# A change to a kernel

A Trainium2 kernel in Tile for eight cores. Each change is traced through the code before it is run; then its result is given, and at the end why.

## The inputs

From the reference program:

~~~python
kernel_name = 'mk_adj_ffn_d2_adj_r2_d70efe'
~~~

The reference program's inputs, by name, type and shape, before any split over the cores:

~~~text
x: bfloat16 [128, 64, 128]
adj: bfloat16 [64, 64]
L0_gnn_w1_loop: bfloat16 [128, 128]
L0_gnn_w1_neigh: bfloat16 [128, 128]
L0_gnn_b1: bfloat16 [128]
L0_gnn_w2_loop: bfloat16 [128, 128]
L0_gnn_w2_neigh: bfloat16 [128, 128]
L0_gnn_b2: bfloat16 [128]
L0_ffn_gate_w: bfloat16 [128, 8]
L0_ffn_gate_b: bfloat16 [8]
L0_ffn_W1: bfloat16 [8, 128, 256]
L0_ffn_b1: bfloat16 [8, 256]
L0_ffn_W2: bfloat16 [8, 256, 128]
L0_ffn_b2: bfloat16 [8, 128]
L1_gnn_W1: bfloat16 [128, 128]
L1_gnn_b1: bfloat16 [128]
L1_gnn_W2: bfloat16 [128, 128]
L1_gnn_b2: bfloat16 [128]
L1_ffn_Wr: bfloat16 [128, 8]
L1_ffn_br: bfloat16 [8]
L1_ffn_W1: bfloat16 [8, 128, 256]
L1_ffn_b1: bfloat16 [8, 256]
L1_ffn_W2: bfloat16 [8, 256, 128]
L1_ffn_b2: bfloat16 [8, 128]
L1_ffn_gamma: bfloat16 [128]
L1_ffn_beta: bfloat16 [128]
~~~

## The kernel

This version passes the check below. Parts that the changes do not touch are left out, as marked.

~~~python
import concourse.bass as bass
from concourse import mybir
F32=mybir.dt.float32; BF=mybir.dt.bfloat16
ALU=mybir.AluOpType; ACT=mybir.ActivationFunctionType; AX=mybir.AxisListType
N=64
FGRID=(64,64)
def prep(tc, nc, pool, psum, ab, ident):
    V=nc.vector
    T=lambda shape,name,dt=F32: pool.tile(shape,dt,name=name)
    I64=ident[0:64,0:64]
    mh=T([64,1],'mh'); nc.gpsimd.memset(mh[:],-0.5)
    a=T([64,64],'a'); V.tensor_copy(out=a[:],in_=ab[:])
    pt=psum.tile([64,128],F32,name='eu',bufs=1)
    nc.tensor.matmul(pt[:,0:64],lhsT=a[:],rhs=I64,start=True,stop=True)
    s2=T([64,64],'s2'); V.tensor_tensor(out=s2[:],in0=pt[:,0:64],in1=a[:],op=ALU.add)
    ad=T([64,64],'ad'); V.tensor_tensor(out=ad[:],in0=a[:],in1=I64,op=ALU.mult)
    V.tensor_tensor(out=ad[:],in0=s2[:],in1=ad[:],op=ALU.subtract)
    deg=T([64,1],'deg'); V.tensor_reduce(out=deg[:],in_=ad[:],axis=AX.X,op=ALU.add)
    pos=T([64,1],'pos'); V.tensor_scalar(out=pos[:],in0=deg[:],scalar1=0.0,scalar2=None,op0=ALU.is_gt)
    V.tensor_scalar(out=deg[:],in0=deg[:],scalar1=1e-30,scalar2=None,op0=ALU.max)
    dis=T([64,1],'dis'); nc.gpsimd.tensor_tensor(out=dis[:],in0=deg[:],in1=mh[:],op=ALU.pow)
    V.tensor_tensor(out=dis[:],in0=dis[:],in1=pos[:],op=ALU.mult)
    pt2=psum.tile([64,128],F32,name='eu',bufs=1)
    nc.tensor.matmul(pt2[:,0:64],lhsT=dis[:,0:1].to_broadcast([64,64]),rhs=I64,start=True,stop=True)
    hd=T([64,1],'hd'); V.tensor_scalar(out=hd[:],in0=dis[:],scalar1=-0.5,scalar2=None,op0=ALU.mult)
    V.tensor_scalar(out=pos[:],in0=pos[:],scalar1=1.0,scalar2=None,op0=ALU.subtract)
    s3=T([64,64],'s3'); V.scalar_tensor_tensor(out=s3[:],in0=s2[:],scalar=hd[:,0:1],in1=pt2[:,0:64],op0=ALU.mult,op1=ALU.mult)
    B=T([64,64],'B')
    V.scalar_tensor_tensor(out=B[:],in0=I64,scalar=pos[:,0:1],in1=s3[:],op0=ALU.mult,op1=ALU.add)
    return B,mh
def lanczos(tc, nc, pool, psum, pre, ident, with_grid, nst):
    V=nc.vector
    def ttr(out,a,b,acc,scale=1.0):
        return V.tensor_tensor_reduce(out=out,in0=a,in1=b,scale=scale,scalar=0.0,op0=ALU.mult,op1=ALU.add,accum_out=acc)
    T=lambda shape,name,dt=F32: pool.tile(shape,dt,name=name)
# ... lines 36 to 38 left out
    LAG=3
    FD,FP=FGRID
    FG=FD+FP
    c8=T([64,1],'c8'); bnd=T([64,1],'bnd'); hp=T([64,1],'hp'); nhp=T([64,1],'nhp'); nX=T([64,FG],'nX')
    if with_grid:
        on64=T([64,64],'on64'); nc.gpsimd.memset(on64[:],1.0)
        qr=T([64,1],'qr'); nc.gpsimd.memset(qr[:],0.25)
        X=T([64,FG],'X'); nc.gpsimd.iota(X[:],pattern=[[1,FG]],base=0,channel_multiplier=FG-1,allow_small_or_imprecise_dtypes=True)
        frow=T([64,2],'frow'); jf=T([64,64],'jf'); n2=T([64,64],'n2_')
        pn=psum.tile([64,128],F32,name='pd',bufs=1)
# ... lines 49 to 66 left out
    AL=T([64,64],'AL')
    KA=T([64,64],'KA')
    IS=T([64,64],'IS')
    SG=T([64,64],'SG')
    RB=T([64,65,65],'RB')
    V.memset(RB[:,0:2],0.0); V.memset(RB[:,1,0:1],1.0)
    V.tensor_copy(out=RB[:,1,64:65],in_=ident[0:64,0:1])
    p0=pool.tile([64,FG],F32,name='p0'); nc.gpsimd.memset(p0[:],0.0)
    p1=pool.tile([64,FG],F32,name='p1'); nc.gpsimd.memset(p1[:],1.0)
# ... lines 76 to 78 left out
    def g_dx(j):
        if not with_grid or not 0<=j<64: return
        dx=pool.tile([64,FG],F32,name='dx',bufs=3)
        nc.scalar.activation(out=dx[:],in_=nX[:],func=ACT.Identity,scale=IS[:,j:j+1],bias=KA[:,j:j+1])
        for k,(e,lo,hi,tg) in enumerate(parts): dxs[k,j]=dx[:,lo:hi]
    def g_mul(k,j,e=None):
        if not with_grid or not 0<=j<64: return
        e_,lo,hi,tg=parts[k]
        e=e or e_
        t=pool.tile([64,hi-lo],F32,name='t'+tg,bufs=2)
        o=e.tensor_tensor(out=t[:],in0=dxs[k,j],in1=state[k][0],op=ALU.mult)
        ts[k,j]=t
        return o
    def g_sub(k,j,e=None):
# ... lines 93 to 96 left out
        pn=pool.tile([64,hi-lo],F32,name='p'+tg,bufs=4)
        e.tensor_tensor(out=pn[:],in0=ts[k,j][:],in1=pp,op=ALU.subtract)
        if j%16==15 and j<63:
            o=[]
            for src in (pn[:],pc):
                a_=pool.tile([64,hi-lo],F32,name='p'+tg,bufs=4)
# ... lines 103 to 107 left out
    ET=mybir.EngineType
    M=B; Ms={}
    with tc.manual_schedule(engines={ET.PE,ET.DVE,ET.Activation,ET.Pool}):
      for j in range(nst):
        last=j==nst-1
        Ub=psum.tile([64,1024],F32,name='eU',bufs=1); U=Ub[:,448:513]
# ... lines 114 to 118 left out
        jk=pool.tile([64,64],F32,name='jk',bufs=2)
        ttr(jk[:],R[:,0:64],R[:,0:64],SG[:,j:j+1])
        V.reciprocal(out=isg,in_=SG[:,j:j+1])
        bound(j)
        g_sub(0,j-3-LAG)
        if not last:
            Ri=pool.tile([64,65],F32,name='Ri',bufs=2)
            ri_=nc.scalar.activation(out=Ri[:],in_=R,func=ACT.Copy,scale=isg) if j else V.tensor_scalar(out=Ri[:],in0=R,scalar1=isg,scalar2=None,op0=ALU.mult)
        g_dx(j-1-LAG)
        jk2=pool.tile([64,64],F32,name='jk2',bufs=2)
# ... lines 129 to 132 left out
        if not last:
            W=pool.tile([64,65],F32,name='W',bufs=2)
            V.scalar_tensor_tensor(out=W[:],in0=U,scalar=isg,in1=Rp,op0=ALU.mult,op1=ALU.subtract)
            td_=g_mul(0,j-2-LAG)
            if td_ is not None: tc.add_manual_dep(td_.ins,ri_.ins.name,mybir.DependencyInfo(mybir.DependencyClass.Sync,mybir.DependencyReason.DATA),reason='one wait for both')
            V.scalar_tensor_tensor(out=Rn,in0=Ri[:],scalar=al,in1=W[:],op0=ALU.mult,op1=ALU.subtract,reverse1=True)
        if j<(61 if with_grid else nst-1):
            B=M
            T1=pool.tile([64,64],F32,name='T1',bufs=2)
            nc.scalar.activation(out=T1[:],in_=R[:,0:64],func=ACT.Copy,scale=W[:,64:65])
            T2=pool.tile([64,64],F32,name='T2',bufs=2)
            nc.scalar.activation(out=T2[:],in_=Rn[:,0:64],func=ACT.Copy,scale=rc)
            M1=pool.tile([64,64],F32,name='M1',bufs=2)
            nc.gpsimd.tensor_tensor(out=M1[:],in0=M[:],in1=T1[:],op=ALU.subtract)
            Mn=pool.tile([64,64],F32,name='M',bufs=3)
            nc.gpsimd.tensor_tensor(out=Mn[:],in0=M1[:],in1=T2[:],op=ALU.subtract)
            M=Mn
# ... lines 150 to 154 left out
        V.tensor_copy(out=isq[:],in_=four(SG))
# ... lines 156 to 164 left out
def signs_phase(tc, nc, pool, psum, L, ident):
    V=nc.vector; T=L['T']; RB=L['RB']; SG=L['SG']
    hf=T([64,32],'hf'); nc.gpsimd.memset(hf[:],0.5)
    sq=T([64,32],'sq'); nc.gpsimd.tensor_tensor(out=sq[:],in0=SG[:,0:32],in1=hf[:],op=ALU.pow)
    SP=T([64,32],'SP'); V.memset(SP[:],1.0)
    C=pool.tile([64,32],F32,name='C',bufs=2); V.tensor_copy(out=C[:],in_=RB[:,1:33,64])
    for j in range(1,32):
        pr=psum.tile([64,32],F32,name='lu',bufs=2)
        nc.tensor.matmul(pr[:],lhsT=ident[0:64,j:j+1].to_broadcast([64,64]),rhs=C[:],start=True,stop=True)
        q=pool.tile([64,1],F32,name='lq',bufs=2)
        V.tensor_scalar(out=q[:],in0=pr[:,j:j+1],scalar1=SP[:,j-1:j],scalar2=0.0,op0=ALU.mult,op1=ALU.is_ge)
        t=pool.tile([64,1],F32,name='lt',bufs=2)
        V.tensor_scalar(out=t[:],in0=q[:],scalar1=-2.0,scalar2=1.0,op0=ALU.mult,op1=ALU.add)
        V.tensor_tensor(out=SP[:,j:j+1],in0=t[:],in1=SP[:,j-1:j],op=ALU.mult)
        if j==31: break
        dg=pool.tile([64,1],F32,name='ldg',bufs=2)
        V.scalar_tensor_tensor(out=dg[:],in0=sq[:,j:j+1],scalar=SP[:,j:j+1],in1=pr[:,j:j+1],op0=ALU.mult,op1=ALU.subtract,reverse1=True)
        rc=pool.tile([64,1],F32,name='lrc',bufs=2); V.reciprocal(out=rc[:],in_=dg[:])
        lc=pool.tile([64,1],F32,name='llc',bufs=2); V.tensor_tensor(out=lc[:],in0=C[:,j:j+1],in1=rc[:],op=ALU.mult)
        Cn=pool.tile([64,32],F32,name='C',bufs=2)
        V.scalar_tensor_tensor(out=Cn[:],in0=pr[:],scalar=lc[:,0:1],in1=C[:],op0=ALU.mult,op1=ALU.subtract,reverse1=True)
        C=Cn
    return SP
def vectors_phase(tc, nc, pool, psum, L, ident):
    V=nc.vector; T=L['T']; ttr=L['ttr']; I64=L['I64']; FG=L['FG']; FD=L['FD']; h=L['h']; W=FG-1
    KA=L['KA']; IS=L['IS']; SG=L['SG']; RB=L['RB']; nX=L['nX']; mh=L['mh']
# ... lines 191 to 196 left out
    XO=T([64,W],'XO'); nc.gpsimd.tensor_scalar(out=XO[:],in0=nX[:,0:W],scalar1=-1.0,scalar2=off[:,0:1],op0=ALU.mult,op1=ALU.add)
# ... lines 198 to 204 left out
    PH=T([64,10,2,8,2],'PH')
    nc.gpsimd.memset(PH[:,0:2],0.0)
    nc.gpsimd.memset(PH[:,0,:,:,0],1.0); nc.gpsimd.memset(PH[:,1,:,:,1],1.0)
    ST=T([64,8,2,2],'ST'); nc.gpsimd.memset(ST[:],0.0); nc.gpsimd.memset(ST[:,0,:,1],1.0)
    P=T([64,FG],'P'); V.tensor_copy(out=P[:,0:FD],in_=L['P'][0]); nc.gpsimd.tensor_copy(out=P[:,FD:FG],in_=L['P'][1])
# ... lines 210 to 214 left out
    V.tensor_tensor(out=d1[:],in0=d1[:],in1=nch[:],op=ALU.add)
    rd=T([64,W],'rd'); V.reciprocal(out=rd[:],in_=d1[:])
    fr=T([64,W],'fr'); V.tensor_tensor(out=fr[:],in0=P[:,0:W],in1=ch[:],op=ALU.mult)
    V.tensor_tensor(out=fr[:],in0=fr[:],in1=rd[:],op=ALU.mult)
    V.scalar_tensor_tensor(out=fr[:],in0=fr[:],scalar=h[:,0:1],in1=XO[:],op0=ALU.mult,op1=ALU.add)
    V.tensor_tensor(out=fr[:],in0=fr[:],in1=ch[:],op=ALU.mult)
    v8=T([64,8],'v8'); V.max(out=v8[:],in_=fr[:])
    cnt=T([64,1],'cnt'); V.tensor_reduce(out=cnt[:],in_=ch[:],axis=AX.X,op=ALU.add)
    pc=psum.tile([64,1],F32,name='vp',bufs=2)
# ... lines 224 to 226 left out
    V.tensor_tensor(out=rk[:],in0=rk[:],in1=nz8[:],op=ALU.mult)
    V.tensor_scalar(out=rk[:],in0=rk[:],scalar1=-1.0,scalar2=None,op0=ALU.add)
    E=T([64,8,64],'E')
    V.tensor_tensor(out=E[:],in0=rk[:].unsqueeze(2).to_broadcast([64,8,64]),in1=ik[:].unsqueeze(1).to_broadcast([64,8,64]),op=ALU.is_equal)
    pl=psum.tile([64,1],F32,name='vp',bufs=2)
# ... lines 232 to 235 left out
    V.scalar_tensor_tensor(out=D2f[:,0],in0=IS[:],scalar=lam[:,0:1],in1=KA[:],op0=ALU.mult,op1=ALU.subtract)
    V.scalar_tensor_tensor(out=D2f[:,1],in0=IS[:,::-1],scalar=lam[:,0:1],in1=KA[:,::-1],op0=ALU.mult,op1=ALU.subtract)
    l8=T([64,1],'l8'); s8=T([64,1],'s8'); EX=T([64,4,64],'EX')
    V.tensor_scalar(out=l8[:],in0=lam[:],scalar1=lam[:,0:1],scalar2=L['c8'][:,0:1],op0=ALU.mult,op1=ALU.mult)
    V.tensor_scalar(out=l8[:],in0=l8[:],scalar1=10.4,scalar2=-1.0,op0=ALU.min,op1=ALU.mult)
    nc.scalar.activation(out=s8[:],in_=l8[:],func=ACT.Exp)
    nc.scalar.activation(out=EX[:],in_=iq[:],func=ACT.Exp,scale=l8[:,0:1])
    SF=EX[:,0]; SFR=EX[:,1]; SI=EX[:,2]; SIR=EX[:,3]
    for i in range(8):
        t=pool.tile([64,2,8,2],F32,name='vt',bufs=2)
        V.tensor_tensor(out=t[:],in0=D2[:,:,:,i].unsqueeze(3).to_broadcast([64,2,8,2]),in1=PH[:,i+1],op=ALU.mult)
        V.tensor_tensor(out=PH[:,i+2],in0=t[:],in1=PH[:,i],op=ALU.subtract)
    for q in range(7):
        t=pool.tile([64,2,2,2],F32,name='vc',bufs=2)
        V.scalar_tensor_tensor(out=t[:],in0=PH[:,8:10,:,q,:],scalar=s8[:,0:1],in1=ST[:,q].unsqueeze(1).to_broadcast([64,2,2,2]),op0=ALU.mult,op1=ALU.mult)
        V.tensor_tensor(out=ST[:,q+1].rearrange("p d c -> p c d"),in0=t[:,:,:,0],in1=t[:,:,:,1],op=ALU.add)
    FF=T([64,2,64],'FF'); F2=T([64,2,64],'F2')
# ... lines 253 to 255 left out
    V.tensor_tensor(out=FF[:],in0=FF[:],in1=F2[:],op=ALU.add)
    Fv=FF[:,0]; Gv=FF[:,1,::-1]
    w=T([64,64],'w_'); V.tensor_tensor(out=w[:],in0=Fv,in1=Gv,op=ALU.mult)
    V.tensor_tensor(out=w[:],in0=w[:],in1=IS[:],op=ALU.mult)
    V.scalar_tensor_tensor(out=w[:],in0=w[:],scalar=-1.0,in1=w[:],op0=ALU.mult,op1=ALU.max)
    mx=T([64,1],'mx'); V.tensor_reduce(out=mx[:],in_=w[:],axis=AX.X,op=ALU.max)
    oh=T([64,64],'oh'); V.tensor_scalar(out=oh[:],in0=w[:],scalar1=mx[:,0:1],scalar2=None,op0=ALU.is_ge)
    jk=pool.tile([64,64],F32,name='jv',bufs=2)
# ... lines 264 to 267 left out
    V.reciprocal(out=ab[:],in_=ab[:])
    m1=T([64,64],'m1_'); m2=T([64,64],'m2_')
    V.scalar_tensor_tensor(out=m1[:],in0=ik[:],scalar=ki[:,0:1],in1=SI,op0=ALU.is_le,op1=ALU.mult)
    V.tensor_tensor(out=ab[:],in0=ab[:],in1=sk[:],op=ALU.mult)
    V.scalar_tensor_tensor(out=m2[:],in0=ik[:],scalar=ki[:,0:1],in1=SIR,op0=ALU.is_gt,op1=ALU.mult)
    z=T([64,64],'z')
    V.scalar_tensor_tensor(out=m1[:],in0=Fv,scalar=ab[:,0:1],in1=m1[:],op0=ALU.mult,op1=ALU.mult)
    V.scalar_tensor_tensor(out=m2[:],in0=Gv,scalar=ab[:,1:2],in1=m2[:],op0=ALU.mult,op1=ALU.mult)
    V.tensor_tensor(out=z[:],in0=m1[:],in1=m2[:],op=ALU.add)
# ... lines 277 to 286 left out
    V.scalar_tensor_tensor(out=df[:],in0=df[:],scalar=dfl[:,0:1],in1=p32[:],op0=ALU.mult,op1=ALU.add)
    V.tensor_scalar(out=df[:],in0=df[:],scalar1=0.0,scalar2=-0.5,op0=ALU.is_lt,op1=ALU.add)
    V.tensor_scalar(out=df[:],in0=df[:],scalar1=rn[:,0:1],scalar2=2.0,op0=ALU.mult,op1=ALU.mult)
    yf=T([64,64],'yf'); V.tensor_scalar(out=yf[:],in0=zs[:],scalar1=df[:,0:1],scalar2=None,op0=ALU.mult)
    return dict(yf=yf,dfl=dfl,lam=lam)
def input_shard_spec():
    return {}
def kernel(tc, ins, outs):
    nc = tc.nc
    V = nc.vector
    PE = nc.tensor
    ET = mybir.EngineType
    NX = 11
    pid = nc.partition_id()
    with tc.sbuf_pool(name="cst", bufs=1) as cp:
        T = lambda shape, name, dt=F32: cp.tile(shape, dt, name=name)
        adjb = T([64, 64], "adjb", BF)
        nc.sync.dma_start(out=adjb[:], in_=ins["adj"][:, :])
        ident = T([128, 128], "ident")
# ... lines 306 to 311 left out
        zro = T([1, 512], "zro", BF)
        one = T([1, 128], "one", BF)
        idb = T([128, 128], "idb", BF)
        half = T([128, NX], "mhalf")
        def layernorm(wk, x, o, eng, nt, tag):
            st = wk.tile([128, nt, 6], F32, name="st" + tag)
            mv = wk.tile([128, nt, 2], F32, name="mv" + tag)
            for t in range(nt):
                V.bn_stats(out=st[:, t], in_=x[:, t])
                V.bn_aggr(out=mv[:, t], in_=st[:, t])
            rs = wk.tile([128, nt], F32, name="rs" + tag)
            nc.gpsimd.tensor_scalar(out=rs[:], in0=mv[:, :, 1], scalar1=1e-5, scalar2=None, op0=ALU.add)
            nc.gpsimd.tensor_tensor(out=rs[:], in0=rs[:], in1=half[:, 0:nt], op=ALU.pow)
            for t in range(nt):
                eng.tensor_scalar(out=o[:, t], in0=x[:, t], scalar1=mv[:, t, 0:1], scalar2=rs[:, t:t + 1],
                                  op0=ALU.subtract, op1=ALU.mult)
        def chunks(nt):
            return [(t, min(4, nt - t)) for t in range(0, nt, 4)]
        def moe(wk, mm, o, xT, cwT, W1, W2, bbase, b2, nt, sel, bcol):
# ... lines 331 to 334 left out
            for e in range(8):
                for (t0, n) in chunks(nt):
# ... lines 337 to 340 left out
                    cb = wk.tile([128, 512], BF, name="cb", bufs=3)
                    V.tensor_copy(out=cb[:, 0:w], in_=pc[:, 0:w])
                    for k in range(2):
                        ph = mm()
                        PE.matmul(ph[:, 0:w], lhsT=W1[:, e, k * 128:k * 128 + 128], rhs=xT[:, sl], start=True, stop=True)
                        h = wk.tile([128, 512], BF, name="h", bufs=3)
                        c = bbase + e * 2 + k
                        nc.scalar.activation(out=h[:, 0:w], in_=ph[:, 0:w], func=ACT.Gelu, bias=bcol[:, c:c + 1])
                        hs = wk.tile([128, 512], BF, name="hs_", bufs=3)
                        V.tensor_tensor(out=hs[:, 0:w], in0=h[:, 0:w], in1=cb[:, 0:w], op=ALU.mult)
                        for t in range(n):
                            PE.matmul(o[:, (t0 + t) * 128:(t0 + t) * 128 + 128], lhsT=hs[:, t * 128:t * 128 + 128],
                                      rhs=W2[:, e, k, :], start=False, stop=(e == 7 and k == 1), skip_group_check=True)
        def to_fm(dst, src, mm, nt):
            for (t0, n) in chunks(nt):
                p = mm(BF)
                for t in range(n):
                    PE.transpose(p[:, t * 128:t * 128 + 128], src[:, t0 + t, :], idb[:])
                nc.scalar.copy(out=dst[:, t0 * 128:(t0 + n) * 128], in_=p[:, 0:n * 128])
        flat = lambda ap: ap.rearrange("p a b -> p (a b)")
        X2 = T([128, 32, 128], "X2")
        FW = T([128, 32, 128], "FW", BF)
# ... lines 363 to 369 left out
        def consts():
            nc.gpsimd.tensor_copy(out=idb[:], in_=ident[:])
            nc.gpsimd.memset(one[:], 1.0)
            nc.gpsimd.memset(zro[:], 0.0)
            nc.gpsimd.memset(half[:], -0.5)
        with tc.If(pid >= 2):
            with tc.sbuf_pool(name="tk", bufs=1) as wk, tc.psum_pool(name="ptk", bufs=1) as psm:
                W = lambda shape, name, dt=F32: wk.tile(shape, dt, name=name)
                consts()
                def mm(dt=F32):
                    return psm.tile([128, 512], dt, name="mm", tag="mm", bufs=4)
# ... lines 381 to 385 left out
                def ldw(name, shape, ap):
                    t = W(shape, name, BF)
                    nc.sync.dma_start(out=t[:], in_=ap)
                    return t
# ... lines 390 to 414 left out
                IA = W([128, 256], "IA", BF)
# ... lines 416 to 432 left out
                for (t0, n) in chunks(NX):
                    p = mm()
                    PE.matmul(p[:, 0:n * 128], lhsT=w1[:, 0], rhs=xaT[:, t0:t0 + n, 0, :], start=True, stop=False)
                    PE.matmul(p[:, 0:n * 128], lhsT=w1[:, 1], rhs=xaT[:, t0:t0 + n, 1, :], start=False, stop=True)
                    nc.scalar.activation(out=h1T[:, t0 * 128:(t0 + n) * 128], in_=p[:, 0:n * 128], func=ACT.Relu, bias=bcol[:, 0:1])
                x1 = W([128, NX, 128], "x1")
                gn = W([128, NX, 128], "gn", BF)
                for t in range(NX):
                    p = mm()
                    PE.matmul(p[:, 0:128], lhsT=h1T[:, t * 128:t * 128 + 128], rhs=w2[:, 1], start=True, stop=True)
                    nc.scalar.copy(out=gn[:, t], in_=p[:, 0:128])
                    p2 = mm()
                    PE.matmul(p2[:, 0:128], lhsT=h1T[:, t * 128:t * 128 + 128], rhs=w2[:, 0], start=True, stop=False)
                    PE.matmul(p2[:, 0:128], lhsT=one[:], rhs=rows[:, 0], start=False, stop=False)
                    PE.matmul(p2[:, 0:128], lhsT=IA[:, 128:256], rhs=gn[:, t], start=False, stop=True)
                    V.scalar_tensor_tensor(out=x1[:, t], in0=p2[:, 0:128], scalar=0.0, in1=xl[:, t], op0=ALU.max, op1=ALU.add)
                    V.scalar_tensor_tensor(out=x1[:, t], in0=x1[:, t], scalar=0.5, in1=xb[:, t], op0=ALU.mult, op1=ALU.add)
                xl2 = W([128, NX, 128], "xl2", BF)
                layernorm(wk, x1, xl2, nc.gpsimd, NX, "b")
                x2T = W([128, NX * 128], "x2T", BF)
                to_fm(x2T, xl2, mm, NX)
                pg = mm()
                for t in range(NX):
                    PE.matmul(pg[:, t * 8:t * 8 + 8], lhsT=x2T[:, t * 128:t * 128 + 128], rhs=gw[:], start=True, stop=False)
                    PE.matmul(pg[:, t * 8:t * 8 + 8], lhsT=one[:], rhs=gb[:, 0], start=False, stop=True)
                bc = lambda ap, n: ap.unsqueeze(2).to_broadcast([ap.shape[0], ap.shape[1], n])
                lg = W([128, NX, 8], "lg")
                V.tensor_copy(out=flat(lg[:]), in_=pg[:, 0:NX * 8])
                mx = W([128, NX], "mx")
                V.tensor_reduce(out=mx[:], in_=lg[:], axis=AX.X, op=ALU.max)
                V.tensor_tensor(out=lg[:], in0=lg[:], in1=bc(mx[:], 8), op=ALU.subtract)
                nc.scalar.activation(out=flat(lg[:]), in_=flat(lg[:]), func=ACT.Exp)
                sm = W([128, NX], "sm")
                V.tensor_reduce(out=sm[:], in_=lg[:], axis=AX.X, op=ALU.add)
                V.reciprocal(out=sm[:], in_=sm[:])
                V.tensor_tensor(out=lg[:], in0=lg[:], in1=bc(sm[:], 8), op=ALU.mult)
                V.tensor_reduce(out=mx[:], in_=lg[:], axis=AX.X, op=ALU.max)
# ... lines 470 to 482 left out
                o = psm.tile([128, 1536], F32, name="acc", bufs=1)
# ... lines 484 to 499 left out
        with tc.collective(replica_groups=[list(range(8))], shared_outs=[evp[:], X2[:, 0:24], FW[:, 0:24]], sems=2) as cc:
# ... lines 501 to 503 left out
            with tc.If(pid < 1) as c0:
                with tc.sbuf_pool(name="e0", bufs=1) as wk, tc.psum_pool(name="pe0", bufs=1) as pse:
                    L = lanczos(tc, nc, wk, pse, pre, ident, True, 64)
                    E_ = wk.tile([64, 512], F32, name="QY")
                    pq = pse.tile([64, 128], F32, name="pd", bufs=1)
# ... lines 509 to 511 left out
                    R = vectors_phase(tc, nc, wk, pse, L, ident)
                    yd = wk.tile([64, 2, 64], F32, name="yd")
                    pq2 = pse.tile([64, 128], F32, name="pd", bufs=1)
# ... lines 515 to 517 left out
                    pu = pse.tile([128, 512], F32, name="pu", bufs=1)
                    fd = wk.tile([64, 128], F32, name="fd")
                    V.tensor_scalar(out=fd[:], in0=ident[0:64, 0:128], scalar1=0.0, scalar2=R["dfl"][:, 0:1], op0=ALU.mult, op1=ALU.add)
                    PE.matmul(pu[:, 128:192], lhsT=fd[:], rhs=L["I64"], start=True, stop=True)
                    id2 = wk.tile([64, 2, 64], F32, name="id2")
# ... lines 523 to 527 left out
            with c0.Else():
                with tc.If(pid < 2) as c1:
                    with tc.sbuf_pool(name="e1", bufs=1) as wk, tc.psum_pool(name="pe1", bufs=1) as pse:
                        L = lanczos(tc, nc, wk, pse, pre, ident, False, 32)
                        SP = signs_phase(tc, nc, wk, pse, L, ident)
                        psg = pse.tile([128, 2], F32, name="pd", bufs=1)
# ... lines 534 to 539 left out
def tail(tc, nc, g):
    V = nc.vector
    PE = nc.tensor
    P = nc.gpsimd
    ident, idb, one, X2, FW, evp, zro, half, pid, ins, outs, consts = (g[k] for k in
        ("ident", "idb", "one", "X2", "FW", "evp", "zro", "half", "pid", "ins", "outs", "consts"))
    fl = lambda ap: ap.rearrange("p a b -> p (a b)")
    base = ((pid + 7) // 8 + (pid + 6) // 8) * 9 + 6
    with tc.sbuf_pool(name="tl", bufs=1) as wk:
        T = lambda shape, name, dt=F32: wk.tile(shape, dt, name=name)
# ... lines 550 to 558 left out
        def ld(name, shape, ap):
            t = T(shape, name, BF)
            nc.sync.dma_start(out=t[:], in_=ap)
            return t
# ... lines 563 to 569 left out
        P.tensor_copy(out=wrf[:], in_=wr[:])
        bcol = T([128, 17], "bcol")
        BU = T([128, 2, 128], "BU", BF)
        P.memset(BU[:], 0.0)
        eps = T([128, 1], "eps")
        P.memset(eps[:], 1e-5)
        dum = T([128, 1], "dum")
# ... lines 577 to 580 left out
        ones = T([128, 128], "ones")
# ... lines 582 to 586 left out
        P.tensor_copy(out=brf[:], in_=gb[:])
        ex = T([16, 16, 64], "ex", BF)
        P.tensor_copy(out=ex[:], in_=ident[0:16, 0:16].unsqueeze(2).to_broadcast([16, 16, 64]))
        exf_ = fl(ex[:])
        ET = mybir.EngineType
        ENG = {ET.PE, ET.DVE, ET.Activation, ET.Pool}
        AC = nc.scalar
        C = lambda n, w=8: T([16, w], n)
        irs = T([128, 8, 2], "irs")
        inm = T([128, 8, 2], "inm")
        fm = T([128, 16], "fm")
        f4b = T([128, 8, 128], "f4b", BF)
        x4T = T([128, 1024], "x4T", BF)
        x3p = T([128, 4, 2, 128], "x3p")
        x3 = T([128, 8, 128], "x3")
        gmb = T([128, 2, 128], "gmb")
        H = T([128, 16, 1024], "H", BF)
        with tc.psum_pool(name="ptg", bufs=1) as psm:
            def mm(dt=F32):
                return psm.tile([128, 512], dt, name="mg", tag="mg", bufs=8)
# ... lines 607 to 623 left out
            with tc.manual_schedule(engines=ENG):
# ... lines 625 to 636 left out
                def Aq(q):
                    p = mm()
                    for t in range(2):
                        PE.matmul(p[:, t * 128:t * 128 + 128], lhsT=fwo[:, q * 2 + t, :], rhs=BU[:, 0], start=True, stop=True)
                    h_ = hT[:, q * 256:q * 256 + 256]
                    if q % 2 == 0:
                        AC.activation(out=h_, in_=p[:, 0:256], func=ACT.Relu, bias=bcol[:, 0:1])
                    else:
                        V.tensor_scalar(out=h_, in0=p[:, 0:256], scalar1=bcol[:, 0:1], scalar2=0.0, op0=ALU.add, op1=ALU.max)
                def Bq(q):
                    for t in range(2):
                        c = (q * 2 + t) * 128
                        PE.matmul(pB[q][:, t * 128:t * 128 + 128], lhsT=hT[:, c:c + 128], rhs=g2[:], start=False, stop=True, skip_group_check=True)
                    (V.tensor_copy if q == 1 else AC.copy)(out=fl(og[:, q * 2:q * 2 + 2]), in_=pB[q][:, 0:256])
                def Uq(q):
                    p2 = mm()
                    PE.matmul(p2[:, 0:256], lhsT=BU[:, 1], rhs=og[:, q * 2:q * 2 + 2], start=True, stop=True)
                    V.tensor_tensor(out=fl(x3[:, q * 2:q * 2 + 2]), in0=p2[:, 0:256], in1=fl(x2o[:, q * 2:q * 2 + 2]), op=ALU.add)
                def Sq(q):
                    for t in range(2):
                        V.bn_stats(out=st[:, q * 2 + t], in_=x3[:, q * 2 + t])
                def half_scale(hh):
                    s = slice(hh * 4, hh * 4 + 4)
                    for t in range(hh * 4, hh * 4 + 4):
                        V.bn_aggr(out=mv[:, t], in_=st[:, t])
                    AC.activation(out=rs[:, s], in_=mv[:, s, 1], func=ACT.Sqrt, bias=eps[:, 0:1])
                def half_scale2(hh):
                    s = slice(hh * 4, hh * 4 + 4)
                    V.reciprocal(out=rs[:, s], in_=rs[:, s])
                    V.scalar_tensor_tensor(out=nm[:, s], in0=mv[:, s, 0], scalar=-1.0, in1=rs[:, s], op0=ALU.mult, op1=ALU.mult)
                    for (o_, i_) in ((irs, rs), (inm, nm)):
                        P.tensor_tensor(out=o_[:, s], in0=i_[:, s].unsqueeze(2).to_broadcast([128, 4, 2]), in1=indb[:].unsqueeze(1).to_broadcast([128, 4, 2]), op=ALU.mult)
                def apply(t, act):
                    if act:
                        AC.activation(out=f4b[:, t], in_=x3[:, t], func=ACT.Identity, scale=rs[:, t:t + 1], bias=nm[:, t:t + 1])
                    else:
                        V.tensor_scalar(out=f4b[:, t], in0=x3[:, t], scalar1=mv[:, t, 0:1], scalar2=rs[:, t:t + 1], op0=ALU.subtract, op1=ALU.mult)
                Aq(0); Aq(1); Aq(2)
                Bq(0); Aq(3); Bq(1); Uq(0); Bq(2); Sq(0); Uq(1); Bq(3); Sq(1)
                half_scale(0)
                Uq(2)
                Sq(2)
                half_scale2(0)
                Uq(3)
                pm = mm()
                PE.matmul(pm[:, 0:16], lhsT=one[:], rhs=zro[:, 0:16], start=True, stop=False, skip_group_check=True)
                def pmt(t):
                    PE.matmul(pm[:, t * 2:t * 2 + 2], lhsT=x3[:, t], rhs=irs[:, t], start=False, stop=False, skip_group_check=True)
                pT = [mm(BF) for hh in range(2)]
                def tr(t):
                    PE.transpose(pT[t // 4][:, t % 4 * 128:t % 4 * 128 + 128], f4b[:, t, :], idb[:])
                for t in range(4):
                    apply(t, True)
# ... lines 690 to 694 left out
                half_scale2(1)
                apply(4, False)
                apply(5, False)
                V.tensor_copy(out=x4T[:, 0:512], in_=pT[0][:])
                apply(6, False)
                apply(7, False)
                AC.activation(out=dum[:], in_=rs[:, 0:1], func=ACT.Gelu)
                for t in range(4, 8):
                    pmt(t)
                    tr(t)
                V.tensor_copy(out=x4T[:, 512:1024], in_=pT[1][:])
                PE.matmul(pm[:, 0:16], lhsT=ones[:], rhs=fl(inm[:]), start=False, stop=True, skip_group_check=True)
                V.tensor_copy(out=fm[:], in_=pm[:, 0:16])
            for tt in range(2):
                for j in range(2):
                    nc.sync.dma_start(out=x3p[tt * 64:tt * 64 + 64, :, j, :], in_=x3[j:128:2, tt:8:2, :])
        with tc.psum_pool(name="ptm", bufs=1) as psm:
            def sm_():
                return psm.tile([128, 512], F32, name="sm", tag="sm", bufs=2)
            o2 = psm.tile([128, 1024], F32, name="o2", bufs=1)
            def W1(c):
                e, k = c // 2, c % 2
                ph = psm.tile([128, 1024], F32, name="ph", tag="ph", bufs=2)
                for hh in range(2):
                    PE.matmul(ph[:, hh * 512:hh * 512 + 512], lhsT=mw1[:, e, k * 128:k * 128 + 128], rhs=x4T[:, hh * 512:hh * 512 + 512], start=True, stop=True)
                AC.activation(out=H[:, c], in_=ph[:], func=ACT.Gelu, bias=bcol[:, 1 + c:2 + c])
            m8, rw, e1, s1, lg = C("m8"), C("rw"), C("e1"), C("s1", 1), C("lg")
            mine = T([128, 8], "mine")
            every = T([128, 8, 8], "every")
            with tc.manual_schedule(engines=ENG):
                W1(0)
                pl = sm_()
                PE.matmul(pl[0:16, 0:8], lhsT=ones[0:1, 0:16], rhs=brf[:], start=True, stop=False)
                PE.matmul(pl[0:16, 0:8], lhsT=fm[:], rhs=wrf[:], start=False, stop=True)
                W1(1)
                V.tensor_copy(out=lg[:], in_=pl[0:16, 0:8])
                V.max(out=m8[:], in_=lg[:])
                V.tensor_scalar(out=lg[:], in0=lg[:], scalar1=m8[:, 0:1], scalar2=None, op0=ALU.subtract)
                P.tensor_tensor(out=e1[:], in0=eul[:], in1=lg[:], op=ALU.pow)
                V.tensor_reduce(out=s1[:], in_=e1[:], axis=AX.X, op=ALU.add)
                V.reciprocal(out=s1[:], in_=s1[:])
                for c in range(2, 5):
                    W1(c)
                pls = sm_()
                PE.matmul(pls[:, 0:8], lhsT=s1[:, 0:1].to_broadcast([16, 128]), rhs=e1[:], start=True, stop=True)
                V.tensor_scalar(out=rw[:], in0=e1[:], scalar1=s1[:, 0:1], scalar2=None, op0=ALU.mult)
                V.tensor_copy(out=mine[:], in_=pls[:, 0:8])
                for c in range(5, 10):
                    W1(c)
            with tc.collective(replica_groups=[list(range(8))], shared_outs=[every[:]], sems=1) as cc:
                (recv,) = cc.sems
                inc = cc.remote_dma_broadcast_einops(every[:], mine[:], remote_sem=recv, repeat="R p f -> S p R f")
                cc.wait_inc(recv, inc, acquire=[every[:]])
# ... lines 748 to 752 left out
            CB = T([128, 2, 8, 8, 64], "CB", BF)
            HS = T([128, 16, 1024], "HS", BF)
# ... lines 755 to 760 left out
            t1 = T([128, 4, 2, 128], "t1")
            def cb(eng, hh, e):
                f = AC.copy if eng is AC else eng.tensor_copy
                f(out=CB[:, hh, e], in_=cbs[:, e, hh * 8:hh * 8 + 8].unsqueeze(2).to_broadcast([128, 8, 64]))
            def hs(eng, c, hh):
                eng.tensor_tensor(out=HS[:, c, hh * 512:hh * 512 + 512], in0=H[:, c, hh * 512:hh * 512 + 512],
                                  in1=CB[:, hh, c // 2].rearrange("p a b -> p (a b)"), op=ALU.mult)
            def W2(c, q, last):
                e, k = c // 2, c % 2
                for j in range(2):
                    PE.matmul(o2[:, q * 256 + j * 128:q * 256 + j * 128 + 128], lhsT=HS[:, c, q * 256 + j:q * 256 + 256:2], rhs=mw2[:, e, k, :],
                              start=False, stop=last, skip_group_check=True)
            def ln_a(q):
                z = o2[:, q * 256:q * 256 + 256].rearrange("p (j d) -> p j d", j=2)
                for j in range(2):
                    V.bn_stats(out=ste[:, q, j], in_=z[:, j])
                for j in range(2):
                    V.bn_aggr(out=mve[:, q, j], in_=ste[:, q, j])
                V.tensor_scalar(out=vae[:, q], in0=mve[:, q, :, 1], scalar1=1e-5, scalar2=None, op0=ALU.add)
                P.tensor_tensor(out=rse[:, q], in0=vae[:, q], in1=half[:, 0:2], op=ALU.pow)
                for j in range(2):
                    V.scalar_tensor_tensor(out=t1[:, q, j], in0=z[:, j], scalar=mve[:, q, j, 0:1], in1=gmb[:, 0], op0=ALU.subtract, op1=ALU.mult)
            def ln_b(q):
                for j in range(2):
                    V.scalar_tensor_tensor(out=fin[:, q, j * 128:j * 128 + 128], in0=t1[:, q, j], scalar=rse[:, q, j:j + 1], in1=x3p[:, q, j], op0=ALU.mult, op1=ALU.add)
            with tc.manual_schedule(engines=ENG):
                V.tensor_reduce(out=ld8[:], in_=every[0:16].rearrange("p r e -> p e r"), axis=AX.X, op=ALU.add)
                V.reciprocal(out=ld8[:], in_=ld8[:])
                V.tensor_scalar(out=ld8[:], in0=ld8[:], scalar1=1280.0 / 64.0, scalar2=1.0, op0=ALU.mult, op1=ALU.min)
                V.tensor_tensor(out=rw[:], in0=rw[:], in1=ld8[:], op=ALU.mult)
                V.max(out=n8[:], in_=rw[:])
                V.tensor_scalar(out=e2[:], in0=n8[:], scalar1=n8[:, 0:1], scalar2=None, op0=ALU.subtract)
                P.tensor_tensor(out=e2[:], in0=eul[:], in1=e2[:], op=ALU.pow)
                V.tensor_scalar(out=oh1[:], in0=rw[:], scalar1=n8[:, 0:1], scalar2=None, op0=ALU.is_ge)
                V.scalar_tensor_tensor(out=a2[:], in0=rw[:], scalar=n8[:, 1:2], in1=oh1[:], op0=ALU.is_ge, op1=ALU.subtract)
                V.tensor_reduce(out=s2[:], in_=e2[:], axis=AX.X, op=ALU.add)
                V.reciprocal(out=s2[:], in_=s2[:])
                V.tensor_scalar(out=xx[:], in0=e2[:, 1:2], scalar1=1.0, scalar2=s2[:, 0:1], op0=ALU.subtract, op1=ALU.mult)
                P.tensor_tensor(out=xx[:], in0=eul[:, 0:1], in1=xx[:], op=ALU.pow)
                P.tensor_tensor(out=x3p[:].rearrange("p q j d -> p (q j) d"), in0=x3p[:].rearrange("p q j d -> p (q j) d"),
                                in1=gmb[:, 1:2].to_broadcast([128, 8, 128]), op=ALU.add)
                V.tensor_scalar(out=x1[:], in0=xx[:], scalar1=1.0, scalar2=None, op0=ALU.add)
                V.scalar_tensor_tensor(out=wd[:], in0=a2[:], scalar=xx[:, 0:1], in1=oh1[:], op0=ALU.mult, op1=ALU.add)
                V.reciprocal(out=x1[:], in_=x1[:])
                V.scalar_tensor_tensor(out=dg[:], in0=wd[:].unsqueeze(2).to_broadcast([16, 8, 16]), scalar=x1[:, 0:1],
                                       in1=ident[0:16, 0:16].unsqueeze(1).to_broadcast([16, 8, 16]), op0=ALU.mult, op1=ALU.mult)
                V.tensor_scalar(out=wd[:], in0=wd[:], scalar1=x1[:, 0:1], scalar2=None, op0=ALU.mult)
                W1(10)
                W1(11)
                pw = sm_()
                PE.matmul(pw[:, 0:128], lhsT=onef, rhs=fl(dg[:]), start=True, stop=True)
                W1(12)
                pt = sm_()
                PE.matmul(pt[0:8, 0:16], lhsT=wd[:], rhs=ident[0:16, 0:16], start=True, stop=True)
                V.tensor_copy(out=fl(cbs[:]), in_=pw[:, 0:128])
                cb(V, 0, 0)
                for e in range(1, 8):
                    cb(P, 0, e)
                V.tensor_copy(out=wdT[:], in_=pt[0:8, 0:16])
                for hh in range(2):
                    PE.matmul(o2[:, hh * 512:hh * 512 + 512], lhsT=one[:], rhs=zro[:], start=True, stop=False, skip_group_check=True)
                W1(13)
                pt2 = sm_()
                PE.matmul(pt2[0:16, 0:128], lhsT=wdT[:], rhs=b2b[:], start=True, stop=True)
                hs(V, 0, 0)
                V.tensor_copy(out=wb2[:], in_=pt2[0:16, 0:128])
                W1(14)
                for q in range(4):
                    for j in range(2):
                        sl = o2[:, q * 256 + j * 128:q * 256 + j * 128 + 128]
                        tk = slice(q * 256 + j, q * 256 + 256, 2)
                        PE.matmul(sl, lhsT=x4T[:, tk], rhs=idb[:], start=False, stop=False, skip_group_check=True)
                        PE.matmul(sl, lhsT=exf_[:, tk], rhs=wb2[:], start=False, stop=False, skip_group_check=True)
                W1(15)
                for e in range(4):
                    cb(P, 1, e)
                for e in range(4, 8):
                    cb(AC, 1, e)
                for c in range(16):
                    if c:
                        hs(V, c, 0)
                    W2(c, 0, c == 15)
                    W2(c, 1, c == 15)
                for c in (12, 13, 14, 15):
                    hs(P, c, 1)
                for c in range(12):
                    hs(V, c, 1)
                    if c == 3:
                        ln_a(0)
                    if c == 5:
                        ln_a(1)
                    if c == 7:
                        ln_b(0)
                    if c == 8:
                        ln_b(1)
                    W2(c, 2, False)
                for c in (12, 13, 14, 15):
                    W2(c, 2, c == 15)
                for c in range(16):
                    W2(c, 3, c == 15)
                ln_a(2)
                ln_a(3)
                ln_b(2)
                ln_b(3)
            ov = outs[0].rearrange("(r b) n d -> r (b n d)", r=8).rearrange("r (q p f) -> q p r f", q=4, f=256)
            with tc.collective(replica_groups=[list(range(8))], shared_outs=[res[:]], sems=4) as cc:
# ... lines 867 to 874 left out
~~~

## The check

Each version is built for the chip and then run in the instruction-level simulator with its race detector on. The run must end, and the outputs must be finite and agree with the reference within bounds. A version can fail by a data race, a semaphore race, a deadlock, NaN or inf, wrong values, a read of memory that it has not written, or a refusal by the build. The simulator fills memory that was never written with NaN and refuses most reads of bytes that still belong to an earlier tile. Tile gives a tile its slot at its first write; tiles of one tag take their slots in the order in which the code first writes them, while other ready work may be reordered; a deadlock over slots is found when the kernel is built. The race detector takes semaphore waits and drains, with what follows from them, as order. Queue order serves between TensorE's matmuls and transposes, except in the row-tile case below; on another engine it does not order a compute instruction's write after an earlier compute instruction's read, whatever the distance. It also counts as data races, when nothing orders them, two engines on one PSUM bank and 32-partition quadrant, reads included; two matmuls from different row tiles of one tiling mode into one bank and quadrant; and two Pool instructions in which different Q7 cores both read or both write the same 16 partitions, the cores being counted from each operand's start partition. A wait on an engine's compute instruction covers its earlier compute instructions. Most reads of SBUF or PSUM bytes last written under another tensor's name are refused, padding included.

## Change 1, to the kernel above

~~~diff
--- before.py
+++ after.py
@@ -447,13 +447,21 @@
                     PE.matmul(p2[:, 0:128], lhsT=IA[:, 128:256], rhs=gn[:, t], start=False, stop=True)
                     V.scalar_tensor_tensor(out=x1[:, t], in0=p2[:, 0:128], scalar=0.0, in1=xl[:, t], op0=ALU.max, op1=ALU.add)
                     V.scalar_tensor_tensor(out=x1[:, t], in0=x1[:, t], scalar=0.5, in1=xb[:, t], op0=ALU.mult, op1=ALU.add)
-                xl2 = W([128, NX, 128], "xl2", BF)
+                xl2 = W([128, NX, 128], "xl2")
                 layernorm(wk, x1, xl2, nc.gpsimd, NX, "b")
                 x2T = W([128, NX * 128], "x2T", BF)
-                to_fm(x2T, xl2, mm, NX)
+                x2Tf = W([128, NX * 128], "x2Tf")
+                gwf = W([128, 8], "gwf")
+                nc.gpsimd.tensor_copy(out=gwf[:], in_=gw[:])
+                for (t0, n) in chunks(NX):
+                    p = mm()
+                    for t in range(n):
+                        PE.transpose(p[:, t * 128:t * 128 + 128], xl2[:, t0 + t, :], ident[:])
+                    nc.scalar.copy(out=x2T[:, t0 * 128:(t0 + n) * 128], in_=p[:, 0:n * 128])
+                    V.tensor_copy(out=x2Tf[:, t0 * 128:(t0 + n) * 128], in_=p[:, 0:n * 128])
                 pg = mm()
                 for t in range(NX):
-                    PE.matmul(pg[:, t * 8:t * 8 + 8], lhsT=x2T[:, t * 128:t * 128 + 128], rhs=gw[:], start=True, stop=False)
+                    PE.matmul(pg[:, t * 8:t * 8 + 8], lhsT=x2Tf[:, t * 128:t * 128 + 128], rhs=gwf[:], start=True, stop=False)
                     PE.matmul(pg[:, t * 8:t * 8 + 8], lhsT=one[:], rhs=gb[:, 0], start=False, stop=True)
                 bc = lambda ap, n: ap.unsqueeze(2).to_broadcast([ap.shape[0], ap.shape[1], n])
                 lg = W([128, NX, 8], "lg")
@@ -678,6 +686,9 @@
                 Sq(2)
                 half_scale2(0)
                 Uq(3)
+                for tt in range(2):
+                    for j in range(2):
+                        nc.sync.dma_start(out=x3p[tt * 64:tt * 64 + 64, :, j, :], in_=x3[j:128:2, tt:8:2, :])
                 pm = mm()
                 PE.matmul(pm[:, 0:16], lhsT=one[:], rhs=zro[:, 0:16], start=True, stop=False, skip_group_check=True)
                 def pmt(t):
@@ -699,15 +710,14 @@
                 apply(6, False)
                 apply(7, False)
                 AC.activation(out=dum[:], in_=rs[:, 0:1], func=ACT.Gelu)
+                PE.matmul(pm[:, 0:16], lhsT=ones[:], rhs=fl(inm[:]), start=False, stop=False, skip_group_check=True)
                 for t in range(4, 8):
                     pmt(t)
                     tr(t)
+                V.tensor_copy(out=fm[:], in_=pm[:, 0:16])
                 V.tensor_copy(out=x4T[:, 512:1024], in_=pT[1][:])
-                PE.matmul(pm[:, 0:16], lhsT=ones[:], rhs=fl(inm[:]), start=False, stop=True, skip_group_check=True)
-                V.tensor_copy(out=fm[:], in_=pm[:, 0:16])
-            for tt in range(2):
-                for j in range(2):
-                    nc.sync.dma_start(out=x3p[tt * 64:tt * 64 + 64, :, j, :], in_=x3[j:128:2, tt:8:2, :])
+                P.tensor_tensor(out=x3p[:].rearrange("p q j d -> p (q j) d"), in0=x3p[:].rearrange("p q j d -> p (q j) d"),
+                                in1=gmb[:, 1:2].to_broadcast([128, 8, 128]), op=ALU.add)
         with tc.psum_pool(name="ptm", bufs=1) as psm:
             def sm_():
                 return psm.tile([128, 512], F32, name="sm", tag="sm", bufs=2)
@@ -722,10 +732,10 @@
             mine = T([128, 8], "mine")
             every = T([128, 8, 8], "every")
             with tc.manual_schedule(engines=ENG):
-                W1(0)
                 pl = sm_()
                 PE.matmul(pl[0:16, 0:8], lhsT=ones[0:1, 0:16], rhs=brf[:], start=True, stop=False)
                 PE.matmul(pl[0:16, 0:8], lhsT=fm[:], rhs=wrf[:], start=False, stop=True)
+                W1(0)
                 W1(1)
                 V.tensor_copy(out=lg[:], in_=pl[0:16, 0:8])
                 V.max(out=m8[:], in_=lg[:])
@@ -733,14 +743,21 @@
                 P.tensor_tensor(out=e1[:], in0=eul[:], in1=lg[:], op=ALU.pow)
                 V.tensor_reduce(out=s1[:], in_=e1[:], axis=AX.X, op=ALU.add)
                 V.reciprocal(out=s1[:], in_=s1[:])
-                for c in range(2, 5):
+                for c in range(2, 4):
                     W1(c)
                 pls = sm_()
                 PE.matmul(pls[:, 0:8], lhsT=s1[:, 0:1].to_broadcast([16, 128]), rhs=e1[:], start=True, stop=True)
                 V.tensor_scalar(out=rw[:], in0=e1[:], scalar1=s1[:, 0:1], scalar2=None, op0=ALU.mult)
                 V.tensor_copy(out=mine[:], in_=pls[:, 0:8])
-                for c in range(5, 10):
+                for c in range(4, 6):
                     W1(c)
+                for hh in range(2):
+                    PE.matmul(o2[:, hh * 512:hh * 512 + 512], lhsT=one[:], rhs=zro[:], start=True, stop=False, skip_group_check=True)
+                for c in range(6, 10):
+                    W1(c)
+                    for j in range(2):
+                        tk = slice((c - 6) * 256 + j, (c - 6) * 256 + 256, 2)
+                        PE.matmul(o2[:, (c - 6) * 256 + j * 128:(c - 6) * 256 + j * 128 + 128], lhsT=x4T[:, tk], rhs=idb[:], start=False, stop=False, skip_group_check=True)
             with tc.collective(replica_groups=[list(range(8))], shared_outs=[every[:]], sems=1) as cc:
                 (recv,) = cc.sems
                 inc = cc.remote_dma_broadcast_einops(every[:], mine[:], remote_sem=recv, repeat="R p f -> S p R f")
@@ -776,11 +793,11 @@
                     V.bn_stats(out=ste[:, q, j], in_=z[:, j])
                 for j in range(2):
                     V.bn_aggr(out=mve[:, q, j], in_=ste[:, q, j])
-                V.tensor_scalar(out=vae[:, q], in0=mve[:, q, :, 1], scalar1=1e-5, scalar2=None, op0=ALU.add)
-                P.tensor_tensor(out=rse[:, q], in0=vae[:, q], in1=half[:, 0:2], op=ALU.pow)
+                AC.activation(out=vae[:, q], in_=mve[:, q, :, 1], func=ACT.Sqrt, bias=eps[:, 0:1])
                 for j in range(2):
                     V.scalar_tensor_tensor(out=t1[:, q, j], in0=z[:, j], scalar=mve[:, q, j, 0:1], in1=gmb[:, 0], op0=ALU.subtract, op1=ALU.mult)
             def ln_b(q):
+                V.reciprocal(out=rse[:, q], in_=vae[:, q])
                 for j in range(2):
                     V.scalar_tensor_tensor(out=fin[:, q, j * 128:j * 128 + 128], in0=t1[:, q, j], scalar=rse[:, q, j:j + 1], in1=x3p[:, q, j], op0=ALU.mult, op1=ALU.add)
             with tc.manual_schedule(engines=ENG):
@@ -797,66 +814,69 @@
                 V.reciprocal(out=s2[:], in_=s2[:])
                 V.tensor_scalar(out=xx[:], in0=e2[:, 1:2], scalar1=1.0, scalar2=s2[:, 0:1], op0=ALU.subtract, op1=ALU.mult)
                 P.tensor_tensor(out=xx[:], in0=eul[:, 0:1], in1=xx[:], op=ALU.pow)
-                P.tensor_tensor(out=x3p[:].rearrange("p q j d -> p (q j) d"), in0=x3p[:].rearrange("p q j d -> p (q j) d"),
-                                in1=gmb[:, 1:2].to_broadcast([128, 8, 128]), op=ALU.add)
                 V.tensor_scalar(out=x1[:], in0=xx[:], scalar1=1.0, scalar2=None, op0=ALU.add)
                 V.scalar_tensor_tensor(out=wd[:], in0=a2[:], scalar=xx[:, 0:1], in1=oh1[:], op0=ALU.mult, op1=ALU.add)
                 V.reciprocal(out=x1[:], in_=x1[:])
                 V.scalar_tensor_tensor(out=dg[:], in0=wd[:].unsqueeze(2).to_broadcast([16, 8, 16]), scalar=x1[:, 0:1],
                                        in1=ident[0:16, 0:16].unsqueeze(1).to_broadcast([16, 8, 16]), op0=ALU.mult, op1=ALU.mult)
                 V.tensor_scalar(out=wd[:], in0=wd[:], scalar1=x1[:, 0:1], scalar2=None, op0=ALU.mult)
-                W1(10)
-                W1(11)
                 pw = sm_()
                 PE.matmul(pw[:, 0:128], lhsT=onef, rhs=fl(dg[:]), start=True, stop=True)
-                W1(12)
+                W1(10)
                 pt = sm_()
                 PE.matmul(pt[0:8, 0:16], lhsT=wd[:], rhs=ident[0:16, 0:16], start=True, stop=True)
                 V.tensor_copy(out=fl(cbs[:]), in_=pw[:, 0:128])
                 cb(V, 0, 0)
                 for e in range(1, 8):
                     cb(P, 0, e)
+                W1(11)
+                hs(V, 0, 0)
                 V.tensor_copy(out=wdT[:], in_=pt[0:8, 0:16])
-                for hh in range(2):
-                    PE.matmul(o2[:, hh * 512:hh * 512 + 512], lhsT=one[:], rhs=zro[:], start=True, stop=False, skip_group_check=True)
-                W1(13)
+                hs(V, 1, 0)
+                W1(12)
                 pt2 = sm_()
                 PE.matmul(pt2[0:16, 0:128], lhsT=wdT[:], rhs=b2b[:], start=True, stop=True)
-                hs(V, 0, 0)
+                W1(13)
+                for c in range(2, 5):
+                    hs(V, c, 0)
                 V.tensor_copy(out=wb2[:], in_=pt2[0:16, 0:128])
+                for c in range(5):
+                    W2(c, 0, False)
                 W1(14)
+                for c in range(5):
+                    W2(c, 1, False)
+                W1(15)
+                for c in range(5, 16):
+                    hs(V, c, 0)
                 for q in range(4):
                     for j in range(2):
                         sl = o2[:, q * 256 + j * 128:q * 256 + j * 128 + 128]
                         tk = slice(q * 256 + j, q * 256 + 256, 2)
-                        PE.matmul(sl, lhsT=x4T[:, tk], rhs=idb[:], start=False, stop=False, skip_group_check=True)
                         PE.matmul(sl, lhsT=exf_[:, tk], rhs=wb2[:], start=False, stop=False, skip_group_check=True)
-                W1(15)
+                for c in range(5, 16):
+                    W2(c, 0, c == 15)
+                    W2(c, 1, c == 15)
                 for e in range(4):
                     cb(P, 1, e)
                 for e in range(4, 8):
                     cb(AC, 1, e)
-                for c in range(16):
-                    if c:
-                        hs(V, c, 0)
-                    W2(c, 0, c == 15)
-                    W2(c, 1, c == 15)
+                AC.activation(out=dum[:], in_=eps[:], func=ACT.Sqrt)
                 for c in (12, 13, 14, 15):
                     hs(P, c, 1)
                 for c in range(12):
                     hs(V, c, 1)
                     if c == 3:
                         ln_a(0)
-                    if c == 5:
+                    if c == 4:
+                        ln_b(0)
+                    if c == 6:
                         ln_a(1)
                     if c == 7:
-                        ln_b(0)
-                    if c == 8:
                         ln_b(1)
                     W2(c, 2, False)
+                    W2(c, 3, False)
                 for c in (12, 13, 14, 15):
                     W2(c, 2, c == 15)
-                for c in range(16):
                     W2(c, 3, c == 15)
                 ln_a(2)
                 ln_a(3)
~~~

### Trace

1. The hunks, in order.
- Token branch: `xl2` becomes fp32 (`[128, 11, 128]`); new tiles `x2Tf` and `gwf`; `to_fm` is replaced by fp32 transposes into `mm()` tiles with two copies out; the gate matmul takes fp32 operands.
- First tail block: four x3p DMAs move to just after `Uq(3)`.
- Same block: the `inm` matmul into `pm` goes before `pmt(4..7)` and gets `stop=False`; `fm` is copied before the second half of `x4T`; the `x3p += gmb[:,1]` add comes in from the last block.
- Second block: `pl` goes before `W1(0)`.
- Same block: the W1 calls are regrouped; the zeroing of `o2` and the `x4T` by `idb` matmuls move here.
- `ln_a`/`ln_b`: Pool pow becomes ACT Sqrt plus a V reciprocal.
- Last block: reordering of `W1`, `hs`, `W2`, `cb`, `ln_a`, `ln_b`; an extra `dum` Sqrt.

2. Transposes: `PE.transpose(p[:, t * 128:t * 128 + 128], xl2[:, t0 + t, :], ident[:])`. The input is fp32, `ident` is `T([128, 128], "ident")` with the default F32, and `p = mm()` is fp32. A transpose writes the input dtype, so output and tile agree. `chunks(11)` gives (0,4), (4,4), (8,3): at most 512 fp32, exactly one bank. The Trainium skill's PSUM page says a transpose with `first_mm` clears only bits of the bank, so earlier 128-column slices keep their data. `ident` is already read by `consts()` before this point. Legal.

3. Two readers of one bank: `nc.scalar.copy(out=x2T..., in_=p...)` and `V.tensor_copy(out=x2Tf..., in_=p...)`. Can ACT and DVE read the bank together? The skill's PSUM page makes two reads by ACT and DVE of one bank and quadrant a collision, and the check counts it. Both name the same tile `p`, though, and Tile serializes any same-bank pair of two engines within a tensor, a pair of reads being such a pair. The branch is not under `manual_schedule`. The later refill of the slot waits for both readers through the release. No race follows.

4. Gate: `lhsT=x2Tf[:, t * 128:...]` [128,128] fp32 against `gwf[:]` [128,8] fp32, then `one` by `gb` in bf16 with `start=False`. Each matmul has its own matching pair of dtypes, and the accumulator is fp32 either way. The first matmul for t=10 sets bits on columns 80..87, and the second adds. A `start=True` for t=1 clears the bits of t=0 only after t=0 has received both its matmuls. `gwf` is written by the Pool copy, an SBUF to SBUF cast. `gw`'s declaration is left out; its use as `rhs=gw[:]` for 8 output columns fits [128,8].

5. `xl2` as fp32 in the unseen lines 470–499: a reader there would meet a new dtype. No printed line shows one; the printed transposes write `x2T` in bf16 exactly as before. Space grows by 2816 bytes for `xl2`, 5632 for `x2Tf` and 32 for `gwf` per partition, some 8.3 KiB; the total cannot be formed. Pool's tensor_scalar writing fp32 with pointer scalars is ordinary.

6. x3p DMAs after `Uq(3)`. `x3` tiles 0..7 are written by `Uq(0..3)`, all of them earlier in the code. SP is outside `ENG`, so its place is not pinned. The four DMAs cover tt 0,1 by j 0,1, which is all of `x3p[128, 4, 2, 128]`: 64 partitions by 4 by 128 each. The Pool add reads x3p, a tracked dependency on all four. Later reads of x3p are in `ln_b` only; the old add is deleted, so it is not applied twice.

7. Does `gmb` exist by then? It is allocated before the `ptg` pool; its writer is left out. Its other printed use is in `ln_a`, much later, so a writer after the first block is conceivable, yet lines 607–623 precede the block. The printed lines do not decide it, and nothing printed shows a late writer.

8. `pm`: `PE.matmul(pm[:, 0:16], lhsT=one..., start=True, stop=False)`, then `pmt`, the `inm` matmul, and `pmt(4..7)`, all `start=False`. The seeding matmul covers columns 0:16 on all quadrants, so every later one adds. `inm` is full after `half_scale2(1)`, which precedes it. No matmul now has `stop=True` before `V.tensor_copy(out=fm[:], in_=pm[:, 0:16])`. The skill's PSUM page gives `last_mm` no observable effect and allows a synchronised read mid-group; every matmul here has `skip_group_check=True`. The fm copy follows `pmt(7)` in the code, so it waits for the complete sum.

9. Second block slots. `ph` has 2 buffers of 2 banks, `sm` 2 banks, `o2` 2 banks: eight, unchanged. `sm` order: pl, pls, pw, pt, pt2. pw takes pl's slot (released by the `lg` copy), pt takes pls's (released by `mine`), pt2 takes pw's (released by the `cbs` copy). `pl` first on PE needs `fm`, already issued on V in the previous block.

10. `o2`: zeroed after W1(5), K=1 with M=128, one matmul per bank, `start=True`. Then c=6 writes columns 0..255, c=7 256..511, c=9 768..1023, from `tk = slice((c-6)*256+j, (c-6)*256+256, 2)`; same columns as the `x4T` matmul removed from the q loop. No later `start=True` into o2 remains, so the bits survive the collective between blocks. PE order keeps zeroing first.

11. Cycle search in the last block. PE: pw, W1(10), pt, W1(11), W1(12), pt2, W1(13), W2(0..4,0), W1(14), W2(0..4,1), W1(15), exf matmuls, W2(5..15). V: cbs copy, cb, hs0, wdT, hs1, hs2..4, wb2, hs5..15. pt2 waits for wdT, which waits for hs0, which waits for H[0] from the earlier block: resolved. wb2 waits for pt2, which needs only wdT and the cbs copy. hs15 waits for gelu 15, which waits for W1(15); W1(15) sits behind W2(4,1), needing hs4 only. The exf matmuls need wb2, ahead of hs5 on V. Pool's `cb(P,0,e)` needs only cbs. No cycle.

12. Coverage of W2: q0 and q1 get c 0..4 and 5..15; q2 and q3 get 0..11 in the loop and 12..15 after. Each pair is added once, and HS[12..15] second half comes from Pool `hs` issued before.

13. LayerNorm: `AC.activation(out=vae[:, q], in_=mve[:, q, :, 1], func=ACT.Sqrt, bias=eps[:, 0:1])`, eps filled with 1e-5, then `V.reciprocal(out=rse[:, q], in_=vae[:, q])` gives 1/sqrt(var+eps), equal to the former pow(-0.5). `half_scale` uses the same pair. At c=3 V emits mve; at c=4 `ln_b(0)` waits for ACT, whose queue ahead holds gelu 15, `cb(AC,1,4..7)` and dum, none waiting for V past c=3. `ln_a(0)` reads bank 0 of o2 (q0, q1) while W2(c,2) and W2(c,3) write columns 512..1023, bank 1. ln_a(2) follows every W2. `dum` is written, never read in printed lines.

14. Weighing: no fault is found in printed lines. The riskiest new access is the ACT and DVE pair of reads of `p` in step 3, closed by Tile's bank-level serialization inside one tensor; next are gmb's unseen writer and unseen readers of `xl2`. The forecast is a pass.

Verdict before the run: it passes the check (chance of passing: 80 in 100).

### Result

The version passed the check.

## Why change 1 passed

A near version read memory that it had not written, or went out of bounds:

~~~text
concourse.bass_interp.WorkerFailure: Worker process crashed during simulation: 1 (exit code 1), 2 (exit code 1), 3 (exit code 1), 4 (exit code 1), 5 (exit code 1), 6 (exit code 1), 7 (exit code 1), 8 (exit code 1)
Worker 1 raised RuntimeError: Attempt to read data for sbuf tensor H_4719 (id: 1577) accessed memory that's uninitialized
(The other workers' errors are in this exception's `raised`, and on stderr.)
~~~

From that version to this one:

~~~diff
--- before.py
+++ after.py
@@ -844,9 +844,9 @@
                     W2(c, 0, False)
                 W1(14)
-                for c in range(5, 16):
-                    hs(V, c, 0)
                 for c in range(5):
                     W2(c, 1, False)
                 W1(15)
+                for c in range(5, 16):
+                    hs(V, c, 0)
                 for q in range(4):
                     for j in range(2):
~~~

The change spreads the `W1` calls between the `hs` and `W2` calls, and each `hs(V, c, 0)` reads `H[:, c]`, written only by the `AC.activation` inside `W1(c)`. The easiest place to break is the loop `for c in range(5, 16):` with `hs(V, c, 0)`: its last trip needs `W1(15)` earlier in the code. This version prints `W1(15)` first, so Tile sees the write of `H[:, 15]` before the read and makes VectorE wait.

The near version differs only in that loop standing after `W1(14)` and before `W1(15)`. Its trips c = 5 to 14 have their writers; trip 15 does not. Tile traces dependencies in code order, so a later write cannot supply an earlier read; it is only an access that must follow that read. All eight workers crashed; worker 1's message names `H_4719` as read while uninitialized. It names no instruction, but the two versions differ only in where this loop stands, and `hs(V, 15, 0)` is its only trip without an earlier writer.

The deciding rule comes from the check, which refuses reads of memory never written, and from the code order. The earlier trips hold too: `W1(0)` to `W1(9)` stand in the previous block, and `W1(10)` to `W1(14)` precede the loop.

On a chip. No chip run of this version is shown, and a pass in the simulator leaves that open.

The trace in hindsight. Step 11 decided it: "hs15 waits for gelu 15, which waits for W1(15)", with `W1(15)` ahead of hs5 to hs15 in the code. It was used for a cycle search, not as a test that H is written before it is read, and step 14 ranked the `p` reads as riskiest, so the real edge was met only in passing.

False in step 11: "which needs only wdT and the cbs copy"; the pt2 matmul also reads `b2b`. Likewise "needing hs4 only": `W2(4,1)` also reads `mw2`. Neither closes a cycle. Step 5 is also wrong that the transposes write `x2T`: they write the fp32 tile `p`, and `nc.scalar.copy` writes `x2T` in bf16.

The passed check, build included, settles the doubts resting on left-out lines: `gmb`'s writer in step 7, unseen readers of `xl2` and space in step 5.

To carry over. When a reorder moves a loop of consumers among calls that fill slices of one tile, compare the loop's last index with the last producer call printed before it, because Tile takes the writer from code order.
